# A change to a kernel

A Trainium2 kernel in raw Bass. Each change is traced through the code before it is run; then its result is given, and at the end why.

## The inputs

From the reference program:

~~~python
kernel_name = 'mk_decoder_preln_d1_seqx_r8_d85b9a'
~~~

The reference program's inputs, by name, type and shape:

~~~text
x: float32 [16, 56, 128]
ctx_1024: float32 [16, 1500, 128]
fside_BxS2_0: float32 [16, 1500]
L0_attn_qkv_w: float32 [384, 128]
L0_attn_qkv_b: float32 [384]
L0_attn_proj_w: float32 [128, 128]
L0_attn_proj_b: float32 [128]
L0_xattn_Wq: float32 [128, 128]
L0_xattn_Wk: float32 [128, 128]
L0_xattn_Wv: float32 [128, 128]
L0_xattn_Wo: float32 [128, 128]
L0_ffn_Wg: float32 [128, 32]
L0_ffn_W1: float32 [32, 128, 64]
L0_ffn_W2: float32 [32, 64, 128]
L0_ffn_W3: float32 [32, 128, 64]
L0_ffn_Ws1: float32 [128, 128]
L0_ffn_Ws2: float32 [128, 128]
L0_ffn_Ws3: float32 [128, 128]
~~~

## The kernel

This version passes the check below. Parts that the changes do not touch are left out, as marked.

~~~python
from contextlib import ExitStack
import numpy as np
import concourse.bass as bass
from concourse import mybir
from concourse.alu_op_type import AluOpType as ALU
F32 = mybir.dt.float32
F16 = mybir.dt.float16
U32 = mybir.dt.uint32
ACT = mybir.ActivationFunctionType
AX = mybir.AxisListType
B, S, D, H = 16, 56, 128, 16
HD = D // H
NKEY, KT = 1500, 12
KP = NKEY // KT
T = B * S
TT = T // 128
G = 4
HG = H // G
ROWS = 98
BIG = 32768.0
TWO_BIGS = float(np.array([BIG, BIG], np.float16).view(np.float32)[0])
SQ = float(HD) ** 0.5
SCALE = 1.0 / SQ
VW = H * (HD + 1)
NE, TOPK, HE = 32, 4, 64
CAP = 4 * T * TOPK // NE
NP = NE // 2
NW = 4
CH = NKEY // 3
NCH = 24
EPS = 1e-5
HALF = T // 2
NFIRST, NREST = 4, 4 * (G - 1)
# ... lines 34 to 43 stand in the diff
    return not isinstance(r, int) or EARLY <= 3 * r + c < B
def used(r, c, use):
    return (prep_live if use[0] in "TKV" else live)(r, c + OFFSET[use[0]])
def misc_index(r, c, use):
    i = 3 * r + c if isinstance(r, int) else c
    n = BEFORE_LOOP + sum(used(0, j, u) for j in range(-2, i) for u in MISC)
# ... lines 50 to 63 stand in the diff
def chunks(s):
    return [(1, 6 + 2 * s + j) if s < 9 else (2, 2 * (s - 9) + j) for j in range(2)]
def build(nc, x_d, ctx_d, bias_d, qkv_w, qkv_b, proj_w, proj_b, wq, wk, wv, wo,
          wg, w1, w2, w3, ws1, ws2, ws3, out_d):
    with ExitStack() as stack:
        sb = lambda n, s, d: stack.enter_context(nc.sbuf_tensor(n, s, d))
        sem = lambda n: stack.enter_context(nc.semaphore(n))
        ident = sb("ident", [128, 128], F32)
        identh = sb("identh", [128, 128], F16)
        grp = sb("grp", [128, G, HG], F32)
        headmask = sb("headmask", [128, HG], F32)
# ... lines 75 to 77 left out
        ones_h = sb("ones_h", [128, 128], F16)
        before = sb("before", [128, 128], F16)
        pairsel = sb("pairsel", [64, NP, 2, HE], F16)
        expert_no = sb("expert_no", [128, NE], F32)
        wnat = sb("wnat", [128, 8, 128], F32)
        wt32 = sb("wt32", [128, 2, 128], F32)
        wt1 = sb("wt1", [128, 8, 128], F16)
        wt2 = sb("wt2", [128, 8, 128], F16)
        wg_sb = sb("wg_sb", [128, NE], F32)
        bq = sb("bq", [128, 2], F32)
        bv = sb("bv", [S, D], F32)
        bp = sb("bp", [128, D], F32)
        xs = sb("xs", [128, TT, D], F32)
        xn = sb("xn", [128, TT, D], F32)
# ... lines 92 to 95 left out
        xt1 = sb("xt1", [128, T], F16)
# ... lines 97 to 100 left out
        qs = sb("qs", [SELF_ROWS, B, H, S], F16)
        late = sb("late", [128, 2, T], F32)
        qd = [late[:].rearrange("p a t -> p (a t)").bitcast(F16).rearrange("p (b h q) -> p b h q", b=B, h=HG),
# ... lines 104 to 109 left out
        ch = [sb(f"ch{n}", [128, 2, KT, D], F16) for n in range(3)]
        ct = sb("ct", [128, 2, KT, 128], F16)
        k12 = sb("k12", [128, 2, NKEY], F16)
# ... lines 113 to 115 left out
        bh32 = sb("bh32", [KP, B, KT], F32)
        bres = sb("bres", [KP, B, KT], F32)
        brow = sb("brow", [KT, B, KP], F16)
        p = [sb(f"p{n}", [128, H * S], F32) for n in range(2)]
        mx = sb("mx", [112, 8, 3], F32)
        mcol = sb("mcol", [112, 8], F32)
        mrow = sb("mrow", [8, 112], F16)
        mself = sb("mself", [112, B, 8], F32)
        mrow_self = sb("mrow_self", [128, 112], F16)
        osb = sb("osb", [128, 224], F32)
        rec = sb("rec", [S, 4, 4], F32)
        tok = sb("tok", [128, D], F32)
        flat = lambda t, d, n, o=0: t[:].rearrange("p a b -> p (a b)").bitcast(d)[:, o:o + n]
        wf = [flat(ks[1], F32, 384, 384 * n).rearrange("p (a b) -> p a b", a=3) for n in range(NW)]
        wh = [flat(ks[1], F16, 512, 768 * NW + 512 * n).rearrange("p (a b) -> p a b", a=4) for n in range(NW)]
# ... lines 131 to 144 left out
        chosen_h = flat(ks[2], F16, 224).rearrange("p (j e) -> p j e", e=NE)
        gpair = flat(ks[2], F16, 448, 256).rearrange("p (j e) -> p j e", e=64)
        gt = flat(ks[2], F16, T, 1024)[0:64]
        ps = stack.enter_context(nc.psum_tensor("ps", [128, 8, 512], F32))
# ... lines 149 to 155 stand in the diff
        const_ok = sem("const_ok")
        big_ok = sem("big_ok")
# ... lines 158 to 163 stand in the diff
        wt1_ok = sem("wt1_ok")
        wt2_ok = sem("wt2_ok")
        ln_step = sem("ln_step")
        rstd_ok = sem("rstd_ok")
# ... lines 168 to 174 left out
        q2_ok = sem("q2_ok")
        ks1_ok = sem("ks1_ok")
        ks2_ok = sem("ks2_ok")
        qd_ok = [sem(f"qd_ok{n}") for n in range(2)]
        qs_ok = [sem(f"qs_ok{n}") for n in range(2)]
# ... lines 180 to 184 left out
        mself_ok = sem("mself_ok")
        mselft_psum = sem("mselft_psum")
        mselfr_ok = sem("mselfr_ok")
        mself_row = sem("mself_row")
        st_done = sem("st_done")
# ... lines 190 to 195 stand in the diff
        o_psum = sem("o_psum")
        xb_ok = sem("xb_ok")
        x_ok = sem("x_ok")
        bias_step = sem("bias_step")
        bt_psum = sem("bt_psum")
        brow_ok = sem("brow_ok")
# ... lines 202 to 204 left out
        k1_ok = sem("k1_ok")
# ... lines 206 to 213 left out
        o_clear = sem("o_clear")
# ... lines 215 to 232 left out
        out_ok = sem("out_ok")
        XA, XB = (0, 512), (512, T)
        SELF_W, CROSS_W = 0, 4
        def split_matmul(out, a1, a2, b1, b2):
# ... lines 237 to 258 stand in the diff
                    return
                if not isinstance(r, int) or 3 * r + c >= 3:
                    sp.wait_ge(ch_ok, 3 * r + c - 2)
                else:
                    sp.wait_ge(ctx_clear, 1)
                sp.dma_start(ctx[c % 3][0:KP], ctx_d[3 * r + c].rearrange("(p t) d -> p t d", t=KT)
# ... lines 265 to 283 stand in the diff
                                     ).then_inc((rest_ok if g else first_ok)[n], 16)
            sp.wait_ge(ks2_ok, 2)
            for g in range(G):
# ... lines 287 to 293 stand in the diff
                key_stacks(0, c)
            sp.wait_ge(mselfr_ok, 1)
# ... lines 296 to 308 stand in the diff
                                 ).then_inc(qsb_ok[n], 16)
                if prep_live(r, c + 2):
                    key_stacks(r, c + 2)
                if live(r, c + 1):
# ... lines 313 to 320 stand in the diff
            for c in (1, 2, 3, 4):
                iteration(4, c)
            def load_experts(n, a, b_, c_):
                for k, w in enumerate((a, b_, c_)):
                    dst = wf[n][:, k, :]
                    sp.dma_start(dst.rearrange("p (e h) -> p e h", e=2) if k < 2 and len(w.shape) == 3 else dst, w
                                 ).then_inc(we_loaded[n], 16)
            sp.wait_ge(st_done, B + KT * (B - 2))
# ... lines 329 to 332 left out
            def load_pair(u, n):
                if not isinstance(u, int) or u >= NW:
                    sp.wait_ge(y_done, 2 * (u - NW) + 2)
# ... lines 336 to 338 left out
            with sp.Fori(1, NP // NW, 1) as r:
# ... lines 340 to 343 left out
            sp.wait_ge(res_ok, 1)
            sp.dma_start(outv[:, 0:4], xs[:, 0:4]).then_inc(out_ok, 16)
            sp.wait_ge(res_ok, 2)
            sp.dma_start(outv[:, 4:7], xs[:, 4:7]).then_inc(out_ok, 16)
            sp.wait_ge(out_ok, 32)
        @block.gpsimd
        def _(pool):
# ... lines 351 to 359 left out
            step(memset(ident[:], 0.0))
            step(select(out=ident[:], in_=ident[:], compare_op=ALU.not_equal, fill=1.0, base=0,
                        pattern=[[-1, 128]], channel_multiplier=1))
            nc.gpsimd.tensor_copy(identh[:], ident[:]).then_inc(ident_ok, 1)
            step(select(out=grp[:], in_=grp[:], compare_op=ALU.is_ge, fill=0.0, base=0,
                        pattern=[[-32, G], [-HD, HG]], channel_multiplier=1))
            select(out=grp[:], in_=grp[:], compare_op=ALU.is_ge, fill=0.0, base=HD - 1,
                   pattern=[[32, G], [HD, HG]], channel_multiplier=-1).then_inc(grp_ok, 1)
# ... lines 368 to 374 left out
                nc.gpsimd.tensor_tensor(rstd[:], veps[:], mhalf[:], ALU.pow).then_inc(rstd_ok, 1)
            def split_ctx(r, c):
                if not live(r, c):
                    return
# ... lines 379 to 386 stand in the diff
                nc.gpsimd.tensor_tensor(ch[n][:, 1], ctx[n][:], ch[n][:, 0], ALU.subtract).then_inc(ch_ok, 1)
            rstd_of(0)
            pool.wait_ge(rstd_ok, 1)
            step(memset(ks[2][96:ROWS].rearrange("p g k -> p (g k)").bitcast(F32), TWO_BIGS))
# ... lines 391 to 394 left out
            for n in range(3):
                last = memset(qsb[n][96:97], BIG)
# ... lines 397 to 412 left out
            for row0 in (0, 32):
                last = select(out=pairsel[:], in_=pairsel[:], compare_op=ALU.not_equal, fill=1.0, base=-row0,
                              pattern=[[-2, NP], [-1, 2], [0, HE]], channel_multiplier=1)
                if row0 == 0:
# ... lines 417 to 426 left out
            def split_experts(u, n, it):
                pool.wait_ge(we_loaded[n], 48 * (it + 1))
                if not isinstance(u, int) or u >= NW:
                    pool.wait_ge(h_psum, 2 * (u - NW) + 2)
                nc.gpsimd.tensor_tensor(wh[n][:, 0:2], wf[n][:, 0:2], zero[:].to_broadcast([128, 2, 128]), ALU.add
                                        ).then_inc(wh_step, 1)
                pool.wait_ge(wh_step, u + 1)
                nc.gpsimd.tensor_tensor(wh[n][:, 2:4], wf[n][:, 0:2], wh[n][:, 0:2], ALU.subtract
# ... lines 435 to 440 left out
                    split_experts(NW * r + n, n, r)
            split_experts(NP, 0, NP // NW)
        @block.tensor
# ... lines 444 to 450 stand in the diff
                last.then_inc(wt_psum, 1)
            def transpose_norm(n):
                for half, (a, z) in enumerate((XA, XB)):
                    pe.wait_ge(xn_ok, TT * n + z // 128)
                    for j in range(a // 128, z // 128):
                        last = tr(ps[:, 2 + half, 128 * j - a:128 * j - a + 128], xn[:, j], ident[:])
                    last.then_inc(xt_psum, 1)
            def project(weight, banks, done):
                for half in range(2):
                    cols = slice(HALF * half, HALF * half + HALF)
# ... lines 461 to 497 stand in the diff
                    if not (isinstance(r, int) and r == 0):
                        pe.wait_ge(mself_ok, b - 3)
                    for pair in range(8):
                        last = mm(ps[0:112, k, S * pair:S * pair + S],
# ... lines 502 to 519 stand in the diff
                for quad in range(4):
                    mm(obank[32 * quad:32 * quad + 27, 0:168], vt[0:keys, 27 * quad:27 * quad + 27],
                       pt[0:keys, 168 * quad:168 * quad + 168], start=first, stop=last_, skip_group_check=True)
                for quad in range(4):
                    done = mm(obank[32 * quad:32 * quad + 9, 168:224], vt[0:keys, 108 + 9 * quad:117 + 9 * quad],
                              pt[0:keys, 672 + S * quad:672 + S * quad + S], start=False, stop=last_,
                              skip_group_check=True)
                done.then_inc(pv_done, 1)
            def pick_heads():
                for k in range(4):
                    last = mm(misc[0:S, 36 * k:36 * k + 36], osb[:, S * k:S * k + S],
                              pick[:, k % 3].rearrange("p a b -> p (a b)"), start=True, stop=True)
                last.then_inc(misc_done, 1)
            def self_step(r, c):
                j, k = 2 * r + c, c % 2
                if self_live(r, c):
                    tokens = bass.ds(S * j, S)
                    if not (isinstance(r, int) and j < 2):
                        pe.wait_ge(exp_done, j - 1)
                    for g in range(G):
                        last = mm(sbank[k][0:S, g // 2, 224 * (g % 2):224 * (g % 2) + 224],
                                  kself[0:SELF_ROWS, g, tokens],
                                  qs[0:SELF_ROWS, bass.ds(j, 1), HG * g:HG * g + HG, :].rearrange("p o h q -> p (o h q)"),
                                  start=True, stop=True)
                    last.then_inc(st_done, 1)
                    if not (isinstance(r, int) and j < 2):
                        pe.wait_ge(vself_ok, j - 1)
                    mm(mbank[k][0:S, 0:D], xt1[:, tokens], wt1[:, SELF_W + 2], start=True, stop=False)
                    mm(mbank[k][0:S, 0:D], xt1[:, tokens], wt2[:, SELF_W + 2], start=False, stop=False)
                    mm(mbank[k][0:S, 0:D], xt2[:, tokens], wt1[:, SELF_W + 2], start=False, stop=True
                       ).then_inc(vself_psum, 1)
                if self_live(r, c - 3):
                    pe.wait_ge(misc_read, self_index(r, c, "tr"))
                    tr(misc[:, 0:128], tok[:], ident[:]).then_inc(misc_done, 1)
# ... lines 554 to 559 left out
                if self_live(r, c - 2):
                    pe.wait_ge(misc_read, self_index(r, c, "sel"))
# ... lines 562 to 572 left out
            def out_project(n):
                for half, (a, z) in enumerate((XA, XB)):
# ... lines 575 to 578 left out
            pe.wait_ge(misc_read, BEFORE_LOOP)
# ... lines 580 to 582 left out
            project(CROSS_W, 4, q_psum)
            def max_chunk(r, c, off, k):
                b, n = 3 * r + c + off, (c + off) % 3
                pair, part = k // 3, k % 3
# ... lines 587 to 591 left out
                if not (isinstance(r, int) and NCH * b + k < 2):
                    pe.wait_ge(mx_read, NCH * b + k - 1)
                mm(mbank[k % 2][0:112, 0:CH], qsb[n][0:ROWS - 1, 2 * pair:2 * pair + 2].rearrange("p h q -> p (h q)"),
                   ks[n][0:ROWS - 1, pair // 2, CH * part:CH * part + CH], start=True, stop=True).then_inc(mx_psum, 1)
            def pv_tile(r, c, t):
# ... lines 597 to 604 stand in the diff
                for s in range(KT):
                    use = MISC[s]
                    if used(r, c, use):
                        if use[0] in "TKV":
                            prepare[use[0]](r, c + 2, int(use[1]))
                        else:
                            pe.wait_ge(misc_read, misc_index(r, c, use))
                        if use == "sel":
                            pe.wait_ge(o_read, B + 3 * r + c)
                            pick_heads()
                        elif use == "tr":
                            tr(misc[:, 0:128], tok[:], ident[:]).then_inc(misc_done, 1)
                        elif use == "mt":
                            pe.wait_ge(mcol_ok, 3 * r + c + 2)
                            tr(misc[0:8, 0:112], mcol[:], ident[0:112, 0:112]).then_inc(misc_done, 1)
                    if live(r, c):
                        if s == 0:
                            pe.wait_ge(mrow_in[c % 3], 16 * (r + c // 3 + 1))
                        pe.wait_ge(exp_done, B + KT * (3 * r + c) + s - 1)
                        for g in range(G):
                            last = mm(sbank[s % 2][0:KP, g // 2, 224 * (g % 2):224 * (g % 2) + 224],
                                      ks[c % 3][0:ROWS, g, KP * s:KP * s + KP],
                                      qsb[c % 3][0:ROWS, HG * g:HG * g + HG].rearrange("p h q -> p (h q)"),
                                      start=True, stop=True)
                        last.then_inc(st_done, 1)
                    if s == 0 and live(r, c - 1):
                        pv_tile(r, c - 1, KT - 1)
                    if s > 0 and live(r, c):
                        pv_tile(r, c, s - 1)
                    for off, k in chunks(s):
                        if live(r, c + off):
                            max_chunk(r, c, off, k)
# ... lines 637 to 643 left out
            pe.wait_ge(misc_read, misc_index(4, 4, "tr") + 1)
# ... lines 645 to 701 left out
            for half, (a, z) in enumerate((XA, XB)):
                pe.wait_ge(yt_ok, 2)
                for j in range(a // 128, z // 128):
                    last = tr(ps[:, half, 128 * j - a:128 * j - a + 128], yt[:, 128 * j:128 * j + 128], ident[:])
                last.then_inc(yt_psum, 1)
        @block.scalar
        def _(act):
            A = nc.scalar.activation
            for half in range(2):
                act.wait_ge(wt_psum, half + 1)
                src = ps[:, half, :].rearrange("p (n e) -> p n e", n=4)
                A(wt32[:, half], src[:, 3], ACT.Copy)
                A(wt1[:, 4 * half:4 * half + 4], src, ACT.Copy).then_inc(wt1_ok, 1)
            def norm_out(n):
                for half, (a, z) in enumerate((XA, XB)):
                    act.wait_ge(xt_psum, 2 * n + half + 1)
                    if n == 2:
                        A(xt32[:, a:z], ps[:, 2 + half, 0:z - a], ACT.Copy)
                    A(xt1[:, a:z], ps[:, 2 + half, 0:z - a], ACT.Copy).then_inc(xt1_ok, 1)
            def second_queries(n):
                act.wait_ge(q2_ok, 2 * n + 2)
                act.wait_ge(mask_ok, 1)
                if n:
                    for k in range(2):
                        act.wait_ge(qs_ok[k], 12 * 16)
                for k, (a, z) in enumerate(((0, QCUT), (QCUT, B))):
                    for h in range(HG):
# ... lines 729 to 735 stand in the diff
                  bias=bq[:, 1:2]).then_inc(ks1_ok, 1)
            for half in range(2):
                act.wait_ge(q_psum, half + 1)
# ... lines 739 to 770 stand in the diff
                    act.wait_ge(st_done, j + 1)
                    if not (isinstance(r, int) and j < 2):
                        act.wait_ge(pv_done, j - 1)
                    A(p[k][0:S].rearrange("p (a c) -> p a c", a=2), sbank[k][0:S, :, 0:448], ACT.Exp,
                      scale=SCALE).then_inc(exp_done, 1)
                if self_live(r, c - 3):
                    act.wait_ge(misc_done, self_index(r, c, "tr") + 1)
                    A(attn[:, bass.ds(S * (j - 3), S)], misc[:, 0:S], ACT.Copy).then_inc(misc_read, 1)
                if self_live(r, c - 1):
                    act.wait_ge(pv_done, j)
                    if self_live(r, c - 2):
                        act.wait_ge(misc_done, self_index(r, c, "sel") + 1)
                    A(osb[:], obank[:, 0:224], ACT.Copy).then_inc(o_read, 1)
# ... lines 784 to 792 left out
            for half in range(2):
                act.wait_ge(q_psum, 2 + half + 1)
                A(q1[:, HALF * half:HALF * half + HALF], ps[:, 4 + half, 0:HALF], ACT.Copy).then_inc(q1_ok, 1)
            second_queries(1)
            act.wait_ge(bias_step, 3)
            def iteration(r, c):
                i = 3 * r + c
                for s in range(KT):
                    use = MISC[s]
                    if used(r, c, use):
                        if use[0] in "KV":
                            take[use[0]](r, c + 2, int(use[1]))
                        elif use == "tr":
                            act.wait_ge(misc_done, misc_index(r, c, use) + 1)
                            A(attn[:, bass.ds(S * (i - 1), S)], misc[:, 0:S], ACT.Copy).then_inc(misc_read, 1)
                        elif use == "mt":
                            act.wait_ge(misc_done, misc_index(r, c, use) + 1)
                            A(mrow[:], misc[0:8, 0:112], ACT.Copy, scale=1.0 / BIG).then_inc(misc_read, 1)
                    if live(r, c):
                        tile = B + KT * i + s
                        act.wait_ge(st_done, tile + 1)
                        act.wait_ge(pv_done, tile - 1)
                        A(p[s % 2][0:KP].rearrange("p (a c) -> p a c", a=2), sbank[s % 2][0:KP, :, 0:448],
                          ACT.Exp, scale=SCALE,
                          bias=bres[:, bass.ds(i, 1), s:s + 1].rearrange("p o t -> p (o t)")).then_inc(exp_done, 1)
                    if s == 0 and live(r, c - 1):
                        act.wait_ge(pv_done, B + KT * i)
                        A(osb[:], obank[:, 0:224], ACT.Copy).then_inc(o_read, 1)
# ... lines 821 to 829 left out
            A(prob, logit, ACT.Exp).then_inc(rt_exp, 1)
            def silu(u, half):
# ... lines 832 to 835 left out
                A(act_sb[half], ps[:, 3 * half, 0:HALF], ACT.Silu).then_inc(silu_ok, 1)
# ... lines 837 to 841 left out
            for half in range(2):
                act.wait_ge(y_done, 2 * NP + 1 + half)
                A(yt[:, HALF * half:HALF * half + HALF], ps[:, 6 + half, 0:HALF], ACT.Copy).then_inc(yt_ok, 1)
        @block.vector
        def _(dve):
            V = nc.vector
            def norm(n):
# ... lines 849 to 858 left out
                for j in range(TT):
                    V.tensor_scalar(xn[:, j], xs[:, j], mv[:, j, 0:1], rstd[:, j:j + 1],
                                    ALU.subtract, ALU.mult).then_inc(xn_ok, 1)
            def norm_out(n):
                for half, (a, z) in enumerate((XA, XB)):
                    dve.wait_ge(xt1_ok, 2 * n + half + 1)
                    V.tensor_tensor(xt2[:, a:z], ps[:, 2 + half, 0:z - a], xt1[:, a:z], ALU.subtract
                                    ).then_inc(xt2_ok, 1)
            def first_queries(n):
                dve.wait_ge(q1_ok, 2 * n + 2)
                dve.wait_ge(mask_ok, 1)
                if n:
                    for k in range(2):
                        dve.wait_ge(qs_ok[k], 12 * 16)
                for k, (a, z) in enumerate(((0, QCUT), (QCUT, B))):
                    shape = [128, z - a, HG, S]
                    V.tensor_tensor(qd[0][:, a:z],
                                    q1[:].rearrange("p (b o q) -> p b o q", b=B, o=1)[:, a:z].to_broadcast(shape),
                                    headmask[:].rearrange("p (a h b) -> p a h b", a=1, b=1).to_broadcast(shape),
                                    ALU.mult).then_inc(qd_ok[k], 1)
# ... lines 879 to 882 left out
            for half in range(2):
                dve.wait_ge(wt1_ok, half + 1)
                V.tensor_tensor(wt2[:, 4 * half:4 * half + 4], ps[:, half, :].rearrange("p (n e) -> p n e", n=4),
                                wt1[:, 4 * half:4 * half + 4], ALU.subtract).then_inc(wt2_ok, 1)
            norm_out(0)
            dve.wait_ge(bias_loaded, 16)
            V.tensor_scalar(bh[:], bcol[:], SQ / BIG, None, ALU.mult).then_inc(bias_step, 1)
            dve.wait_ge(bias_step, 1)
            V.tensor_copy(bh32[:], bh[:]).then_inc(bias_step, 1)
            dve.wait_ge(bias_step, 2)
# ... lines 893 to 899 stand in the diff
                V.scalar_tensor_tensor(k12[:, 1, cols], ps[:, half, 0:HALF], bq[:, 1:2], k12[:, 0, cols],
                                       ALU.add, ALU.subtract).then_inc(ks2_ok, 1)
            for half in range(2):
                cols = slice(HALF * half, HALF * half + HALF)
                dve.wait_ge(q1_ok, half + 1)
                V.scalar_tensor_tensor(q2[:, cols], ps[:, 4 + half, 0:HALF], bq[:, 0:1], q1[:, cols],
# ... lines 906 to 918 stand in the diff
                    b = 4 * r + k
                    dve.wait_ge(mself_psum, b + 1)
                    V.tensor_reduce(mself[:, bass.ds(b, 1), :].rearrange("p o k -> p (o k)"),
                                    ps[0:112, k, 0:8 * S].rearrange("p (k s) -> p k s", k=8),
                                    axis=AX.X, op=ALU.max, negate=True).then_inc(mself_ok, 1)
# ... lines 924 to 937 stand in the diff
                part = misc[0:S, 0:144].rearrange("p (k a e) -> p k a e", k=4, a=4)
                V.reciprocal(rec[:], part[:, :, :, HD]).then_inc(norm_step, 1)
                dve.wait_ge(norm_step, batches + 1)
                V.tensor_tensor(tok[0:S, 0:96].rearrange("p (a k e) -> p k a e", a=4, k=3), part[:, 0:3, :, 0:HD],
                                rec[:, 0:3, :].rearrange("p k (a o) -> p k a o", o=1).to_broadcast([S, 3, 4, HD]),
                                ALU.mult)
                V.tensor_tensor(tok[0:S, 96:128].rearrange("p (a e) -> p a e", a=4), part[:, 3, :, 0:HD],
                                rec[:, 3, :].rearrange("p (a o) -> p a o", o=1).to_broadcast([S, 4, HD]),
                                ALU.mult).then_inc(misc_read, 1)
            def self_step(r, c):
                j, k = 2 * r + c, c % 2
                if self_live(r, c):
                    dve.wait_ge(vself_psum, j + 1)
                    if not (isinstance(r, int) and j < 2):
                        dve.wait_ge(pv_done, j - 1)
                    V.tensor_tensor(v[2][0:S, k].rearrange("p (h e) -> p h e", h=H)[:, :, 0:HD],
                                    mbank[k][0:S, 0:D].rearrange("p (h e) -> p h e", h=H),
                                    bv[:].rearrange("p (h e) -> p h e", h=H), ALU.add).then_inc(vself_ok, 1)
                if self_live(r, c - 2):
                    dve.wait_ge(misc_done, self_index(r, c, "sel") + 1)
                    normalize(j - 2)
            dve.wait_ge(ones_ok, 1)
            dve.wait_ge(brow_ok, 1)
# ... lines 961 to 968 left out
            def add_to_x(first_bank, source, before, done, start):
                for half, (a, z) in enumerate(((0, 4), (4, TT))):
# ... lines 971 to 979 left out
            for half in range(2):
                cols = slice(HALF * half, HALF * half + HALF)
                dve.wait_ge(q1_ok, 2 + half + 1)
                V.tensor_tensor(q2[:, cols], ps[:, 4 + half, 0:HALF], q1[:, cols], ALU.subtract).then_inc(q2_ok, 1)
            first_queries(1)
            def iteration(r, c):
                i = 3 * r + c
                for s in range(KT):
                    use = MISC[s]
                    if used(r, c, use):
                        if use[0] in "TK":
                            take[use[0]](r, c + 2, int(use[1]))
                        elif use == "sel":
                            dve.wait_ge(misc_done, misc_index(r, c, use) + 1)
                            normalize(B + i - 1)
                    for off, k in chunks(s):
                        if not live(r, c + off):
                            continue
                        b = i + off
                        dve.wait_ge(mx_psum, NCH * b + k + 1)
                        if k == 0 and not (isinstance(r, int) and b == 0):
                            dve.wait_ge(mcol_ok, b)
                        V.tensor_reduce(mx[:, k // 3, k % 3:k % 3 + 1], mbank[k % 2][0:112, 0:CH],
                                        axis=AX.X, op=ALU.max).then_inc(mx_read, 1)
                        if k == NCH - 1:
                            dve.wait_ge(mx_read, NCH * (b + 1))
                            V.tensor_reduce(mcol[:], mx[:], axis=AX.X, op=ALU.max, negate=True).then_inc(mcol_ok, 1)
# ... lines 1007 to 1054 left out
            V.tensor_copy(gt, ps[0:64, 5, :].bitcast(F16)[:, 0:T]).then_inc(gt_ok, 1)
# ... lines 1056 to 1081 left out
    (x, ctx, bias, qkv_w, qkv_b, proj_w, proj_b, wq, wk, wv, wo, wg, w1, w2, w3, ws1, ws2, ws3) = args
# ... lines 1083 to 1085 left out
~~~

## The check

Each version is built for the chip and then run in the instruction-level simulator with its race detector on. The run must end, and the outputs must be finite and agree with the reference within bounds. A version can fail by a data race, a semaphore race, a deadlock, NaN or inf, wrong values, a read of memory that it has not written, or a refusal by the build. The simulator fills memory that was never written with NaN and refuses most reads of bytes that still belong to an earlier tile. The race detector takes semaphore waits and drains, with what follows from them, as order. Queue order serves between TensorE's matmuls and transposes, except in the row-tile case below; on another engine it does not order a compute instruction's write after an earlier compute instruction's read, whatever the distance. It also counts as data races, when nothing orders them, two engines on one PSUM bank and 32-partition quadrant, reads included; two matmuls from different row tiles of one tiling mode into one bank and quadrant; and two Pool instructions in which different Q7 cores both read or both write the same 16 partitions, the cores being counted from each operand's start partition. A wait on an engine's compute instruction covers its earlier compute instructions. Most reads of SBUF or PSUM bytes last written under another tensor's name are refused, padding included.

## Change 1, to the kernel above

~~~diff
--- before.py
+++ after.py
@@ -34,10 +34,10 @@
 QCUT = 4
 SELF_ROWS = 97
 EARLY = 2
-PREP = ["T0", "K0", "T1", "K1", "T2", "K2", "V0", "V1", "V2"]
+PREP = ["T0", "T1", "T2", "K0", "K1", "K2", "V0", "V1", "V2"]
 MISC = ["T0", "K0", "T1", "K1", "T2", "K2", "sel", "V0", "V1", "V2", "mt", "tr"]
 OFFSET = {"T": 2, "K": 2, "V": 2, "s": -1, "t": -1, "m": 1}
-BEFORE_LOOP = EARLY * len(PREP) + 2 * B
+BEFORE_LOOP = 2 * B
 def live(r, c):
     return not isinstance(r, int) or 0 <= 3 * r + c < B
 def prep_live(r, c):
@@ -50,14 +50,14 @@
     n += [u for u in MISC if used(0, i, u)].index(use)
     return n if isinstance(r, int) else n + 3 * len(MISC) * r
 def batch_index(r, c, use):
-    if isinstance(r, int) and 3 * r + c < EARLY:
-        return len(PREP) * (3 * r + c) + PREP.index(use)
     return misc_index(r, c - 2, use)
+def early(r, c):
+    return isinstance(r, int) and 3 * r + c < EARLY
 def self_uses(j):
     return [u for u, lag in (("tr", 3), ("sel", 2)) if 0 <= j - lag < B]
 def self_index(r, c, use):
     j = 2 * r + c if isinstance(r, int) else c
-    n = EARLY * len(PREP) + sum(len(self_uses(k)) for k in range(j)) + self_uses(j).index(use)
+    n = sum(len(self_uses(k)) for k in range(j)) + self_uses(j).index(use)
     return n if isinstance(r, int) else n + 2 * 2 * r
 def self_live(r, c):
     return not isinstance(r, int) or 0 <= 2 * r + c < B
@@ -149,7 +149,6 @@
         sbank = [ps[:, 0:2, :], ps[:, 2:4, :]]
         mbank = [ps[:, 4, :], ps[:, 5, :]]
         misc = ps[:, 6, :]
-        misch = misc.bitcast(F16)
         obank = ps[:, 7, :]
         ident_ok = sem("ident_ok")
         grp_ok = sem("grp_ok")
@@ -158,6 +157,7 @@
         const_step = sem("const_step")
         mask_ok = sem("mask_ok")
         w_loaded = sem("w_loaded")
+        b_loaded = sem("b_loaded")
         x_loaded = sem("x_loaded")
         bias_loaded = sem("bias_loaded")
         wt_psum = sem("wt_psum")
@@ -190,6 +190,8 @@
         exp_done = sem("exp_done")
         pv_done = sem("pv_done")
         o_read = sem("o_read")
+        prep_psum = sem("prep_psum")
+        prep_read = {u: sem(f"prep_read{u}") for u in "TKV"}
         misc_done = sem("misc_done")
         misc_read = sem("misc_read")
         norm_step = sem("norm_step")
@@ -237,22 +239,31 @@
             nc.tensor.matmul(out, a1, b1, start=True, stop=False)
             nc.tensor.matmul(out, a1, b2, start=False, stop=False)
             return nc.tensor.matmul(out, a2, b1, start=False, stop=True)
+        def use_filled(r, c, use):
+            if early(r, c):
+                return prep_psum, len(PREP) * (3 * r + c) + PREP.index(use) + 1
+            return misc_done, batch_index(r, c, use) + 1
+        def use_read(r, c, use):
+            if early(r, c):
+                return prep_read[use[0]], 3 * (3 * r + c) + int(use[1]) + 1
+            return misc_read, batch_index(r, c, use) + 1
+        def use_bank(r, c, j):
+            return ps[:, (6, 4, 5)[j], :] if early(r, c) else misc
         block = stack.enter_context(nc.Block())
         @block.sync
         def _(sp):
             sp.dma_start(xs[:], x_d.rearrange("b s d -> (b s) d").rearrange("(j p) d -> p j d", p=128)
                          ).then_inc(x_loaded, 16)
-            for n in range(3):
-                sp.dma_start(wnat[:, n, :], qkv_w[n * 128:(n + 1) * 128, :]).then_inc(w_loaded, 16)
+            sp.dma_start(wnat[:, 0:3, :], qkv_w.rearrange("(n p) d -> p n d", n=3)).then_inc(w_loaded, 16)
             for n, w in enumerate((proj_w, wq, wk, wv, wo)):
                 sp.dma_start(wnat[:, 3 + n, :], w).then_inc(w_loaded, 16)
             qb = qkv_b.rearrange("(n p a) -> n p a", n=3, a=1)
             for n in range(2):
-                sp.dma_start(bq[:, n:n + 1], qb[n]).then_inc(w_loaded, 16)
+                sp.dma_start(bq[:, n:n + 1], qb[n]).then_inc(b_loaded, 16)
             row = lambda a: a.rearrange("(o n) -> o n", o=1)
-            sp.dma_start(bv[:], row(qkv_b[256:384]).to_broadcast([S, D])).then_inc(w_loaded, 16)
-            sp.dma_start(bp[:], row(proj_b).to_broadcast([128, D])).then_inc(w_loaded, 16)
-            sp.dma_start(wg_sb[:], wg).then_inc(w_loaded, 16)
+            sp.dma_start(bv[:], row(qkv_b[256:384]).to_broadcast([S, D])).then_inc(b_loaded, 16)
+            sp.dma_start(bp[:], row(proj_b).to_broadcast([128, D])).then_inc(b_loaded, 16)
+            sp.dma_start(wg_sb[:], wg).then_inc(b_loaded, 16)
             sp.dma_start(bcol[:], bias_d.rearrange("b (p t) -> p b t", t=KT)).then_inc(bias_loaded, 16)
             def load_ctx(r, c):
                 if not live(r, c):
@@ -265,19 +276,19 @@
                              ).then_inc(ctx_loaded[c % 3], 16)
             for c in range(3):
                 load_ctx(0, c)
-            def query_stacks(n):
-                for k, (a, z) in enumerate(((0, QCUT), (QCUT, B))):
-                    sp.wait_ge(qd_ok[k], 5 * n + 5)
-                    for g in range(G):
-                        for row0, part in ((0, 0), (32, 0), (64, 1)):
-                            sp.dma_start(qs[row0:row0 + 32, a:z, HG * g:HG * g + HG, :],
-                                         qd[part][32 * g:32 * g + 32, a:z]).then_inc(qs_ok[k], 16)
+            def query_stacks(n, k):
+                a, z = ((0, QCUT), (QCUT, B))[k]
+                sp.wait_ge(qd_ok[k], 5 * n + 5)
+                for g in range(G):
+                    for row0, part in ((0, 0), (32, 0), (64, 1)):
+                        sp.dma_start(qs[row0:row0 + 32, a:z, HG * g:HG * g + HG, :],
+                                     qd[part][32 * g:32 * g + 32, a:z]).then_inc(qs_ok[k], 16)
             def key_stacks(r, c):
                 n, b = c % 3, 3 * r + c
                 for g in range(G):
                     sp.dma_start(ks[n][96:97, g, :].rearrange("o (t k) -> o t k", t=KT),
                                  brow[:, bass.ds(b, 1), :]).then_inc((rest_ok if g else first_ok)[n], 16)
-                sp.wait_ge(misc_read, batch_index(r, c, "K2") + 1)
+                sp.wait_ge(*use_read(r, c, "K2"))
                 for g in range(G):
                     for row0, part in ((0, 0), (32, 1), (64, 0)):
                         sp.dma_start(ks[n][row0:row0 + 32, g, :], k12[32 * g:32 * g + 32, part, :]
@@ -287,7 +298,8 @@
                 for row0, part in ((0, 0), (32, 1), (64, 0)):
                     sp.dma_start(kself[row0:row0 + 32, g, :], k12[32 * g:32 * g + 32, part, 0:T]
                                  ).then_inc(kself_ok, 16)
-            query_stacks(0)
+            query_stacks(0, 0)
+            query_stacks(0, 1)
             sp.wait_ge(brow_ok, 1)
             sp.wait_ge(big_ok, 1)
             for c in range(EARLY):
@@ -296,13 +308,13 @@
             sp.dma_start(qs[96:97].rearrange("o b (k h) q -> o (b k) (h q)", k=8), mrow_self[:]
                          ).then_inc(mself_row, 16)
             sp.wait_ge(st_done, B)
-            query_stacks(1)
+            query_stacks(1, 0)
             def iteration(r, c):
                 if prep_live(r, c + 3) and (not isinstance(r, int) or 3 * r + c >= 0):
                     load_ctx(r, c + 3)
                 n, b = (c + 2) % 3, 3 * r + c + 2
                 if live(r, c + 2):
-                    sp.wait_ge(qs_ok[isinstance(r, int) and b < QCUT and 0 or 1], 2 * 12 * 16)
+                    sp.wait_ge(qs_ok[0 if isinstance(r, int) and b < QCUT else 1], 2 * 12 * 16)
                     if prep_live(r, c + 2):
                         sp.wait_ge(st_done, B + KT * (b - 2))
                     sp.dma_start(qsb[n][0:96], qs[0:96, bass.ds(b, 1)].rearrange("p o h q -> p (o h) q")
@@ -313,8 +325,10 @@
                     sp.wait_ge(misc_read, misc_index(r, c, "mt") + 1)
                     sp.dma_start(qsb[(c + 1) % 3][97:98].rearrange("o (k h) q -> o k (h q)", k=8), mrow[:]
                                  ).then_inc(mrow_in[(c + 1) % 3], 16)
-            for c in (-2, -1, 0):
+            for c in (-2, -1):
                 iteration(0, c)
+            query_stacks(1, 1)
+            iteration(0, 0)
             with sp.Fori(0, 4, 1) as r:
                 for c in (1, 2, 3):
                     iteration(r, c)
@@ -379,8 +393,10 @@
                 n, b = c % 3, 3 * r + c
                 pool.wait_ge(ctx_loaded[n], 16 * (r + c // 3 + 1))
                 if not isinstance(r, int) or b >= 3:
-                    pool.wait_ge(misc_done, batch_index(r, c - 3, "T2") + 1 if isinstance(r, int)
-                                 else misc_index(r, c - 4, "T0"))
+                    if isinstance(r, int):
+                        pool.wait_ge(*use_filled(r, c - 3, "T2"))
+                    else:
+                        pool.wait_ge(misc_done, misc_index(r, c - 4, "T0"))
                 nc.gpsimd.tensor_tensor(ch[n][:, 0], ctx[n][:], zero[:].to_broadcast([128, KT, D]), ALU.add
                                         ).then_inc(ch_step, 1)
                 pool.wait_ge(ch_step, b + 1)
@@ -444,7 +460,7 @@
         def _(pe):
             mm, tr = nc.tensor.matmul, nc.tensor.transpose
             pe.wait_ge(ident_ok, 1)
-            pe.wait_ge(w_loaded, 13 * 16)
+            pe.wait_ge(w_loaded, 6 * 16)
             for half in range(2):
                 for n in range(4):
                     last = tr(ps[:, half, 128 * n:128 * n + 128], wnat[:, 4 * half + n], ident[:])
@@ -461,37 +477,42 @@
                     split_matmul(ps[:, banks + half, 0:HALF], wt1[:, weight], wt2[:, weight],
                                  xt1[:, cols], xt2[:, cols]).then_inc(done, 1)
             def ctx_transpose(r, c, j):
-                pe.wait_ge(misc_read, batch_index(r, c, f"T{j}"))
+                if not early(r, c):
+                    pe.wait_ge(misc_read, batch_index(r, c, f"T{j}"))
+                elif 3 * r + c:
+                    pe.wait_ge(*use_read(r, c - 1, f"V{j}"))
                 pe.wait_ge(ch_ok, 3 * r + c + 1)
+                bank = use_bank(r, c, j).bitcast(F16)
                 for part in range(2):
                     for t in range(4):
                         o = 512 * part + 128 * t
-                        last = tr(misch[:, o:o + 128], ch[c % 3][:, part, 4 * j + t], identh[:])
-                last.then_inc(misc_done, 1)
+                        last = tr(bank[:, o:o + 128], ch[c % 3][:, part, 4 * j + t], identh[:])
+                last.then_inc(use_filled(r, c, "T0")[0], 1)
             def key_project(r, c, j):
-                pe.wait_ge(misc_read, batch_index(r, c, f"K{j}"))
+                if early(r, c):
+                    pe.wait_ge(*use_read(r, c, f"T{j}"))
+                else:
+                    pe.wait_ge(misc_read, batch_index(r, c, f"K{j}"))
                 c1, c2 = ct[:, 0, 4 * j:4 * j + 4, 0:KP], ct[:, 1, 4 * j:4 * j + 4, 0:KP]
-                out = misc[:, 0:CH].rearrange("p (t k) -> p t k", t=4)
-                split_matmul(out, wt1[:, CROSS_W + 1], wt2[:, CROSS_W + 1], c1, c2).then_inc(misc_done, 1)
+                out = use_bank(r, c, j)[:, 0:CH].rearrange("p (t k) -> p t k", t=4)
+                split_matmul(out, wt1[:, CROSS_W + 1], wt2[:, CROSS_W + 1], c1, c2
+                             ).then_inc(use_filled(r, c, "K0")[0], 1)
             def value_project(r, c, j):
-                pe.wait_ge(misc_read, batch_index(r, c, f"V{j}"))
+                if early(r, c):
+                    pe.wait_ge(*use_read(r, c, f"K{j}"))
+                else:
+                    pe.wait_ge(misc_read, batch_index(r, c, f"V{j}"))
                 for t in range(4):
-                    last = split_matmul(misc[0:KP, 128 * t:128 * t + 128],
+                    last = split_matmul(use_bank(r, c, j)[0:KP, 128 * t:128 * t + 128],
                                         ct[:, 0, 4 * j + t, 0:KP], ct[:, 1, 4 * j + t, 0:KP],
                                         wt1[:, CROSS_W + 2], wt2[:, CROSS_W + 2])
-                last.then_inc(misc_done, 1)
+                last.then_inc(use_filled(r, c, "V0")[0], 1)
             prepare = {"T": ctx_transpose, "K": key_project, "V": value_project}
             transpose_norm(0)
             pe.wait_ge(wt2_ok, 2)
             pe.wait_ge(xt2_ok, 2)
             project(SELF_W + 1, 0, k_psum)
             project(SELF_W, 4, q_psum)
-            pe.wait_ge(bias_step, 2)
-            for b in range(B):
-                last = tr(ps[0:KT, (2, 3, 6, 7)[b // 4], 128 * (b % 4):128 * (b % 4) + KP],
-                          bh32[:, b], ident[0:KP, 0:KP])
-            last.then_inc(bt_psum, 1)
-            pe.wait_ge(brow_ok, 1)
             def self_maxima(r):
                 for k in range(4):
                     b = 4 * r + k
@@ -502,18 +523,29 @@
                                   qs[0:96, bass.ds(b, 1), 2 * pair:2 * pair + 2, :].rearrange("p o h q -> p (o h q)"),
                                   kself[0:96, pair // 2, bass.ds(S * b, S)], start=True, stop=True)
                     last.then_inc(mself_psum, 1)
-            for use in PREP:
+            pe.wait_ge(q2_ok, 2)
+            for use in PREP[0:6]:
                 prepare[use[0]](0, 0, int(use[1]))
+            pe.wait_ge(bias_step, 2)
+            for b in range(B):
+                last = tr(ps[0:KT, (2, 3, 0, 7)[b // 4], 128 * (b % 4):128 * (b % 4) + KP],
+                          bh32[:, b], ident[0:KP, 0:KP])
+            last.then_inc(bt_psum, 1)
+            for use in PREP[6:]:
+                prepare[use[0]](0, 0, int(use[1]))
+            pe.wait_ge(brow_ok, 1)
             pe.wait_ge(kself_ok, 12 * 16)
             pe.wait_ge(qs_ok[0], 12 * 16)
             self_maxima(0)
-            for use in PREP:
+            for use in PREP[0:3]:
                 prepare[use[0]](0, 1, int(use[1]))
             pe.wait_ge(qs_ok[1], 12 * 16)
             with pe.Fori(1, B // 4, 1) as r:
                 self_maxima(r)
+            for use in PREP[3:]:
+                prepare[use[0]](0, 1, int(use[1]))
             pe.wait_ge(mself_ok, B)
-            tr(ps[:, 4, 0:112], mself[:].rearrange("p b k -> p (b k)"), ident[0:112, 0:112]).then_inc(mselft_psum, 1)
+            tr(ps[:, 0, 0:112], mself[:].rearrange("p b k -> p (b k)"), ident[0:112, 0:112]).then_inc(mselft_psum, 1)
             pe.wait_ge(mselfr_ok, 1)
             pe.wait_ge(mself_row, 16)
             def times_v(vt, pt, keys, first, last_):
@@ -597,8 +629,10 @@
                 tile = B + KT * (3 * r + c) + t
                 pe.wait_ge(exp_done, tile + 1)
                 if t == 0:
-                    pe.wait_ge(misc_read, batch_index(r, c, "V2") + 1 if isinstance(r, int)
-                               else misc_index(r, c, "T0"))
+                    if isinstance(r, int):
+                        pe.wait_ge(*use_read(r, c, "V2"))
+                    else:
+                        pe.wait_ge(misc_read, misc_index(r, c, "T0"))
                     pe.wait_ge(o_read, B + 3 * r + c)
                 times_v(v[c % 3][:, t], p[t % 2], KP, t == 0, t == KT - 1)
             def iteration(r, c):
@@ -729,7 +763,7 @@
                         A(qd[1][:, a:z, h, :], q2[:].rearrange("p (b q) -> p b q", b=B)[:, a:z], ACT.Copy,
                           scale=headmask[:, h:h + 1]).then_inc(qd_ok[k], 1)
             norm_out(0)
-            act.wait_ge(w_loaded, 13 * 16)
+            act.wait_ge(b_loaded, 5 * 16)
             for half in range(2):
                 act.wait_ge(k_psum, half + 1)
                 A(k12[:, 0, HALF * half:HALF * half + HALF], ps[:, half, 0:HALF], ACT.Identity,
@@ -739,32 +773,35 @@
                 A(q1[:, HALF * half:HALF * half + HALF], ps[:, 4 + half, 0:HALF], ACT.Identity,
                   bias=bq[:, 0:1]).then_inc(q1_ok, 1)
             second_queries(0)
-            act.wait_ge(bt_psum, 1)
-            for k, bank in enumerate((2, 3, 6, 7)):
-                last = A(brow[:, 4 * k:4 * k + 4, :],
-                         ps[0:KT, bank, :].rearrange("p (b k) -> p b k", b=4)[:, :, 0:KP], ACT.Copy)
-            last.then_inc(brow_ok, 1)
             def take_keys(r, c, j):
-                act.wait_ge(misc_done, batch_index(r, c, f"K{j}") + 1)
+                act.wait_ge(*use_filled(r, c, f"K{j}"))
                 if j == 0:
                     if isinstance(r, int) and 3 * r + c == 0:
                         act.wait_ge(kself_ok, 12 * 16)
                     else:
                         act.wait_ge(first_ok[(c - 1) % 3], 16 * NFIRST * (r + (c - 1) // 3 + 1))
                         act.wait_ge(rest_ok[(c - 1) % 3], 16 * NREST * (r + (c - 1) // 3 + 1))
-                A(k12[:, 0, CH * j:CH * j + CH], misc[:, 0:CH], ACT.Copy).then_inc(k1_ok, 1)
+                A(k12[:, 0, CH * j:CH * j + CH], use_bank(r, c, j)[:, 0:CH], ACT.Copy).then_inc(k1_ok, 1)
             def take_values(r, c, j):
-                act.wait_ge(misc_done, batch_index(r, c, f"V{j}") + 1)
+                act.wait_ge(*use_filled(r, c, f"V{j}"))
                 A(v[c % 3][0:KP, 4 * j:4 * j + 4, :].rearrange("p t (h e) -> p t h e", h=H)[:, :, :, 0:HD],
-                  misc[0:KP, :].rearrange("p (t h e) -> p t h e", t=4, h=H), ACT.Copy).then_inc(misc_read, 1)
+                  use_bank(r, c, j)[0:KP, :].rearrange("p (t h e) -> p t h e", t=4, h=H), ACT.Copy
+                  ).then_inc(use_read(r, c, "V0")[0], 1)
             take = {"K": take_keys, "V": take_values}
+            for use in PREP[3:6]:
+                take[use[0]](0, 0, int(use[1]))
+            act.wait_ge(bt_psum, 1)
+            for k, bank in enumerate((2, 3, 0, 7)):
+                last = A(brow[:, 4 * k:4 * k + 4, :],
+                         ps[0:KT, bank, :].rearrange("p (b k) -> p b k", b=4)[:, :, 0:KP], ACT.Copy)
+            last.then_inc(brow_ok, 1)
             act.wait_ge(ones_ok, 1)
-            for b in range(EARLY):
-                for use in PREP:
-                    if use[0] in "KV":
-                        take[use[0]](0, b, int(use[1]))
+            for use in PREP[6:]:
+                take[use[0]](0, 0, int(use[1]))
+            for use in PREP[3:]:
+                take[use[0]](0, 1, int(use[1]))
             act.wait_ge(mselft_psum, 1)
-            A(mrow_self[:], ps[:, 4, 0:112], ACT.Copy, scale=1.0 / BIG).then_inc(mselfr_ok, 1)
+            A(mrow_self[:], ps[:, 0, 0:112], ACT.Copy, scale=1.0 / BIG).then_inc(mselfr_ok, 1)
             def self_step(r, c):
                 j, k = 2 * r + c, c % 2
                 if self_live(r, c):
@@ -893,7 +930,7 @@
             V.scalar_tensor_tensor(bres[:].rearrange("p b t -> p (b t)"), bh32[:].rearrange("p b t -> p (b t)"),
                                    -BIG / SQ, bcol[:].rearrange("p b t -> p (b t)"), ALU.mult, ALU.add
                                    ).then_inc(bias_step, 1)
-            dve.wait_ge(w_loaded, 13 * 16)
+            dve.wait_ge(b_loaded, 5 * 16)
             for half in range(2):
                 cols = slice(HALF * half, HALF * half + HALF)
                 dve.wait_ge(ks1_ok, half + 1)
@@ -906,13 +943,14 @@
                                        ALU.add, ALU.subtract).then_inc(q2_ok, 1)
             first_queries(0)
             def take_ctx(r, c, j):
-                dve.wait_ge(misc_done, batch_index(r, c, f"T{j}") + 1)
+                dve.wait_ge(*use_filled(r, c, f"T{j}"))
                 V.tensor_copy(ct[:, :, 4 * j:4 * j + 4, :],
-                              misch[:, :].rearrange("p (a t k) -> p a t k", a=2, t=4)).then_inc(misc_read, 1)
+                              use_bank(r, c, j).bitcast(F16).rearrange("p (a t k) -> p a t k", a=2, t=4)
+                              ).then_inc(use_read(r, c, "T0")[0], 1)
             def take_keys(r, c, j):
                 dve.wait_ge(k1_ok, 3 * (3 * r + c) + j + 1)
-                V.tensor_tensor(k12[:, 1, CH * j:CH * j + CH], misc[:, 0:CH],
-                                k12[:, 0, CH * j:CH * j + CH], ALU.subtract).then_inc(misc_read, 1)
+                V.tensor_tensor(k12[:, 1, CH * j:CH * j + CH], use_bank(r, c, j)[:, 0:CH],
+                                k12[:, 0, CH * j:CH * j + CH], ALU.subtract).then_inc(use_read(r, c, "K0")[0], 1)
             take = {"T": take_ctx, "K": take_keys}
             def self_maxima(r):
                 for k in range(4):
@@ -924,14 +962,15 @@
             for n in range(2):
                 V.memset(p[n][:], 0.0)
             V.memset(tok[:], 0.0).then_inc(clear_ok, 1)
-            for b in range(EARLY):
-                for use in PREP:
-                    if use[0] in "TK":
-                        take[use[0]](0, b, int(use[1]))
-                if b == 0:
-                    self_maxima(0)
+            for use in PREP[0:6]:
+                take[use[0]](0, 0, int(use[1]))
+            self_maxima(0)
+            for use in PREP[0:3]:
+                take[use[0]](0, 1, int(use[1]))
             with dve.Fori(1, B // 4, 1) as r:
                 self_maxima(r)
+            for use in PREP[3:6]:
+                take[use[0]](0, 1, int(use[1]))
             V.tensor_tensor(xs[:], xs[:], bp[:].rearrange("p (o d) -> p o d", o=1).to_broadcast([128, TT, D]),
                             ALU.add).then_inc(xb_ok, 1)
             def normalize(batches):
~~~

### Trace

1. The diff, in order.
- PREP is reordered to T,T,T,K,K,K,V,V,V. BEFORE_LOOP drops from 2*9+2*16=50 to 32. `batch_index` and `self_index` lose their early terms, and `early` is added.
- `misch` is removed. The semaphores b_loaded, prep_psum and prep_read{T,K,V} are added.
- `use_filled`, `use_read` and `use_bank` are added; early batches use banks 6, 4, 5 for j=0, 1, 2.
- Sync: qkv_w becomes one DMA, biases count on b_loaded, query_stacks is split by k, and key_stacks waits through use_read.
- Pool: the ctx split waits through use_filled.
- PE: w_loaded 6*16, prep functions on three banks, bias transposes moved into banks 2, 3, 0, 7, mself transpose in bank 0.
- ACT and DVE: takes reordered, waits on b_loaded, brow and mrow_self read bank 0.

2. Load counts. w_loaded gets 1+5 DMAs = 96, and PE waits 6*16 = 96. b_loaded gets 2+1+1+1 = 5 DMAs = 80, and ACT and DVE wait 80. Shape: `qkv_w.rearrange("(n p) d -> p n d", n=3)` gives [128,3,128] against wnat[:,0:3,:]. Rows n*128+p match the old loop. PE used w_loaded 13*16 earlier and so covered wg_sb, bp and bv for later readers. bq is read by ACT and DVE after 80; bv in DVE self_step and bp in the DVE add come after the DVE wait. wg_sb's reader stands in left-out lines; if PE reads it, PE has by then waited on DVE results such as ks2-derived kself_ok (DVE k12 write after b_loaded, ACT likewise), so order follows transitively.

3. misc_index starts. In the loop, early uses no longer touch misc_done. Self phase: 14 sel for j=2..15 and... `sel` is used where 0<=j-2<16 and `tr` where 0<=j-3<16, 16 each, so 32 in all. BEFORE_LOOP = 32 matches. self_index(0,2,"sel") = 0, and PE waits misc_read>=0. The first post-self misc use has index 32.

4. First writes of banks by PE. k_psum uses banks 0,1; q_psum banks 4,5; xt banks 2,3. `pe.wait_ge(q2_ok, 2)` stands before PREP[0:6]. q2_ok 2 is DVE finishing its read of 4,5; DVE waits q1_ok, so ACT's reads of 4,5 are done too. T0 in bank 6: nothing earlier. T1 in 4, T2 in 5 are closed by q2_ok. Each T for batch 0 waits only ch_ok 1 (`elif 3*r+c` is false). prep_psum 1, 2, 3.

5. Does q2_ok reach 2 without PE? DVE's q2 needs q_psum via q1_ok; ks2_ok needs ks1. No PE dependence on a later step. DVE also needs bias_loaded and bias steps first; no cycle.

6. K0, K1, K2 of batch 0: PE waits prep_read T >= j+1 and writes bank (6,4,5)[j]. DVE take_ctx j waits prep_psum j+1. DVE order: first_queries(0), memsets, T0..T2, K0..K2. K fill counts are 4, 5, 6. ACT take K_j waits 4+j, with kself_ok 192 at j=0. kself DMAs need ks2_ok 2: no PE. ACT writes k12 part 0, k1_ok j+1; DVE subtracts and increments prep_read K to j+1. k12 DVE part-1 write after the kself DMA read: it follows k1_ok, which followed kself_ok. Closed.

7. Could PE's K matmuls read ct while DVE writes another j? ct slices are disjoint per j. For batch 1, DVE T_j writes ct[...4j..] after batch-0 K_j and V_j matmuls read it. PE T_j of batch 1 follows in queue order and its prep_psum 10+j is a later matmul-class completion, covering the V reads. Closed.

8. Bias transposes: banks 2, 3, 0, 7. Bank 0: read by ACT (ks1_ok) and DVE (ks2_ok). PE has q2_ok 2, and the DVE instruction incrementing q2_ok follows ks2, with a wait covering earlier ones. Banks 2,3: xt2_ok 2 waited. b//4 = 2 gives bank 0, and ACT's `(2, 3, 0, 7)` agrees. bt_psum 1. ACT waits bt_psum after K0..K2, and PE emits bt after K2 matmul, so no cycle: PE's K matmuls need T reads by DVE only. bias_step 2 is early in DVE.

9. V of batch 0: PE waits prep_read K >= j+1, writes banks. prep_psum 7, 8, 9. ACT then takes V with use_filled 7..9, after brow_ok and ones_ok. prep_read V 1..3. The ACT write to v[0] after the ones clear waits ones_ok, as before.

10. brow_ok wait on PE precedes self_maxima(0), which writes banks 0..3: bank 0,2,3 brow reads are then complete. Bank 1 was read by ks2. mself_psum 1..4 from r=0 Python int; DVE waits them after K2 take. kself_ok 192, qs_ok[0] 192: sync query_stacks(0,0) needs qd_ok[0] 5, made by ACT second_queries(0) (4 heads) plus DVE. ACT order has that before K takes. Fine.

11. Sync order: kself DMAs, query_stacks(0,0), (0,1), brow_ok, big_ok, key_stacks(0,0) (prep_read K >= 3), key_stacks(0,1) (K >= 6). Before key_stacks(0,1), first_ok/rest_ok of slot 0 let ACT take K of batch 1. brow_ok comes from ACT after K0..K2, before it needs anything from key_stacks. No cycle. Count: ACT at (0,1), j=0, waits first_ok[0] 64 and rest_ok[0] 192: one row DMA plus 3 per g gives 4 and 12. Match.

12. Batch 1 T: PE waits prep_read V >= j+1 (use_read(0,0,"V{j}") = j+1) and ch_ok 2. Bank j was last read by ACT's V_j. DVE's earlier reads of it precede V via K. DVE takes T of batch 1 after self_maxima(0): prep_psum 10, 11, 12. PE then waits qs_ok[1] 192 and runs r=1..3 of self_maxima, writing banks 0..3, waiting mself_ok b-3. At b=4 that is 1; DVE has done it. DVE loop r waits mself_psum b+1, in step. Then K of batch 1: prep_read T 4+j, reached since DVE took T before the loop. Fill 13..15. ACT K waits 13..15, k1_ok 4..6; DVE K after the loop, prep_read K 4..6. V: wait K 4+j, fill 16..18, ACT, prep_read V 4..6.

13. Is any of prep_psum's waits a semaphore race? One producer engine, monotone. prep_read T and K come from DVE only, V from ACT only. prep_read per-letter avoids mixed engines. Formula for batch 1: 3*1+j+1 = 4+j. Match.

14. mself transpose: PE waits mself_ok 16, writes bank 0; last reader there was DVE at b=12 (k=0), covered. ACT reads bank 0 after mselft_psum; PE waits mselfr_ok before self steps write sbank[0] = banks 0,1. mbank 4,5: the first self_step writes bank 4 with vself at j=0 with no wait for j<2. Prior readers: bank 4 batch-1 V1 by ACT and bank 5 V2 by ACT, both before mrow_self in ACT order; PE's mselfr_ok wait covers them. DVE's batch-1 K1, K2 reads of 4,5: V matmuls waited prep_read K 5, 6. Closed. Bank 6 first self use `sel` at misc_read>=0: V0 read by ACT covered by mselfr_ok likewise; DVE K0 read covered by the K wait. Bank 7 obank: brow read by ACT, covered by brow_ok.

15. DVE's later readers of misc: normalize waits misc_done self_index+1; PE and ACT order holds. tr waits on misc_read, shared by DVE normalize and ACT tr: chained by PE through every wait.
j=3: uses tr (batch 0) and sel (batch 1). Index sel j=2 → 0; tr j=3 → 1; sel j=3 → 2. tr waits 1, sel waits 2. Dynamic form 4r with two per step: the r=0 base for c is sum over k<c, and each pair of steps adds 4. Match with steady trips from r=0.

16. DVE in the loop: batch_index for c-2 with batch ≥2 gives misc_index(r,c-2). For (0,2): misc_index(0,0,"T0"), i=0: n = 32 + uses of j=-2,-1. At j=-2, T/K/V need prep_live(0,-2+2=0) with 0 < EARLY, false; live(-1)... "mt" offset 1 gives -1, false. At j=-1: mt with batch 0 live, so 1. Index 33. PE's wait for the mt at index 32 fits.

17. Pool split_ctx: static r at b>=3 waits use_filled(0, 0, "T2") for b=3: early, so prep_psum 3 (PREP.index T2 = 2, +1). ch[0] was read by T0..T2 of batch 0: correct under the new order. load_ctx for batch 3 waits ch_ok 3r+c-2 unchanged. With c at r=0, `c-3` when c=3 gives (0,0): r int. Dynamic r uses misc_index(r,c-4,"T0"), whose value is the count before T0 of batch b-2, after T2 of batch b-3. If the first dynamic trip has b-3 in an early batch, misc_done does not certify its reads directly, yet PE order puts those transposes before any misc_done in the loop; for the earliest such b = 4 the index is at least 33, a count reached only by later PE instructions. That holds.

18. pv_tile: static (r, c, "V2") for early batch 0 waits prep_read V 3; dynamic (r,c) waits misc_index(r,c,"T0"), at r=0, c=1 of the Fori: batch 1, misc_read>=misc_index(0,1,T0). It must show v[1] written by batch 1's V2, from ACT. ACT's V2 for batch 1 precedes mrow_self, and PE waited mselfr_ok. Closed. For dynamic key_stacks (r≥0 batch c+2 ≥3) batch_index uses misc_index; unaffected.

19. Sync second round: query_stacks(1,0) needs qd_ok[0] 10, then iterations -2 and -1, then query_stacks(1,1), then (0,0). Iteration(-2): live batch 0 → waits qs_ok[0] 384 (12+12 DMAs, 24*16 = 384). b = 0 < 4. Iteration(-1): batch 1, same. Then `if live(r, c+1)` waits for mt of batch 0: misc_index(0,-1,"mt") + 1 = 33, from ACT after PE max chunks of batch 0.
Could that block on query_stacks(1,1)? PE iteration(-1) needs qsb[0] and ks[0] for batch 0 and, in chunks with off, perhaps batch 1 from qsb[1]; sync issues qsb[1] in iteration(-1) before waiting mt. PE, ACT and DVE need q2/second_queries(1) complete, which require qs_ok[k] 12*16, already done. Nothing in iterations -2 or -1 waits qs_ok[1] 384. Iteration(0,0): batch 2, b<4, qs_ok[0]. Batch 3 at dynamic r=0, c=1 waits qs_ok[1] 384 only, but batch 3 lies in k=0's half. The sync engine already waited qs_ok[0] 384 in iteration -2. Closed.

20. Overwrites: query_stacks(1,1) writes qs[:, 4:16] after st_done 16, still held from earlier. qd k=1 half: qd overlays `late`; its left-out later users come after the loop, and iteration at dynamic r≥0 waits qs_ok[1] 384, so the overlay order is still available through qsb. Row 96 of qs is not touched by stacks.

21. `mself_row` and the PE wait list: removed `pe.wait_ge(brow_ok,1)` before PREP now sits before self_maxima. key_stacks row 96 reads brow after sync's own brow_ok wait. The K-before-brow ACT reorder leaves kself_ok first needed at K0, and kself DMAs precede the brow wait on sync. Closed.

22. Build limits: five new semaphores, b_loaded, prep_psum and three prep_read, add to names already listed; the printed list shows fewer than the 256 on the core, of which some are reserved. A PE transpose of fp16 in bank view: `ps[:, 4, :].bitcast(F16)` is 1024 halfwords, 8 blocks of 128, the same form as misch.

23. Weighing: nothing stands as a fault. The riskiest new access is the batch-0 T1 write to bank 4 beside q1/q2 reads, closed by `pe.wait_ge(q2_ok, 2)`; next is bank 4 in the first self step, closed by `pe.wait_ge(mselfr_ok, 1)`. The forecast is a pass, with residual risk in the left-out lines.

Verdict before the run: it passes the check (chance of passing: 82 in 100).

### Result

The version passed the check.

## Why change 1 passed

A near version failed with a data race:

~~~text
PsumBankConflict: PSUM bank conflict (core 0): PE WRITE(ps) and the earlier DVE WRITE(ps) both use PSUM bank 7, partitions 0-31, and nothing orders them: the earlier instruction is DVE instruction #69 and engine PE is only synchronized with DVE instructions through #67.
Prior Instruction I-5444 : DVE Memset wait:S[brow_ok]>=1 out=[dt.float32@ps_set+3584:[[4096, 128], [1, 224]]] mode=Const constant=0  update:S[o_clear]++1
[cut]
~~~

From that version to this one:

~~~diff
--- before.py
+++ after.py
@@ -546,5 +546,5 @@
                 prepare[use[0]](0, 1, int(use[1]))
             pe.wait_ge(mself_ok, B)
-            tr(ps[:, 7, 0:112], mself[:].rearrange("p b k -> p (b k)"), ident[0:112, 0:112]).then_inc(mselft_psum, 1)
+            tr(ps[:, 0, 0:112], mself[:].rearrange("p b k -> p (b k)"), ident[0:112, 0:112]).then_inc(mselft_psum, 1)
             pe.wait_ge(mselfr_ok, 1)
             pe.wait_ge(mself_row, 16)
@@ -802,5 +802,5 @@
                 take[use[0]](0, 1, int(use[1]))
             act.wait_ge(mselft_psum, 1)
-            A(mrow_self[:], ps[:, 7, 0:112], ACT.Copy, scale=1.0 / BIG).then_inc(mselfr_ok, 1)
+            A(mrow_self[:], ps[:, 0, 0:112], ACT.Copy, scale=1.0 / BIG).then_inc(mselfr_ok, 1)
             def self_step(r, c):
                 j, k = 2 * r + c, c % 2
~~~

The sensitive place is the bank of the one-off transpose of `mself`. It used bank 4 before; early preparation now uses bank 4 for T1, K1 and V1, and no wait printed between batch 1's V1 and the transpose covers ACT's read of it.

`tr(ps[:, 0, 0:112], mself[:]...` uses bank 0 instead. Its last users there are PE's `self_maxima` at b=12 and the DVE reduction of it, and `pe.wait_ge(mself_ok, B)` with B=16 covers that reduction. ACT's earlier `brow` reads of bank 0 are covered by `pe.wait_ge(brow_ok, 1)`. ACT then reads bank 0 after `mselft_psum`, and PE resumes only after `mselfr_ok`.

The near version put both the transpose and ACT's read in bank 7. There DVE instruction #69, a Memset of 224 columns that waits `brow_ok` and raises `o_clear`, clears `obank`. The message says PE is synchronized with DVE only through #67, so `mself_ok` and the preparation waits do not reach #69. The message does not name the PE instruction; it is likely the transpose, the only line besides ACT's read that differs.

The deciding rule comes from the check and the message: two engines on one PSUM bank and quadrant need an order. The Trainium skill's PSUM page also calls such an overlap a hardware error. The near version was not run on a chip.

The trace in hindsight. The forecast was right. Step 14 decided it: bank 0's last reader before the transpose is DVE at b=12, and `mself_ok` 16 covers it, while `mselfr_ok` guards the later writes. Step 3 says "14 sel for j=2..15"; the condition `0 <= j - lag < B` gives 16, j=2..17, as its own next words say. The total of 32 stands. Step 14 closes bank 7 with ACT's `brow` read alone and never names the DVE Memset of `obank`; that instruction is in left-out lines, and the wait that orders it before `times_v` is not printed either. Step 2 on `wg_sb` and step 20 on `late` also rested on left-out lines. The pass settles those doubts for the simulator only.

To carry over. When a one-off PSUM use moves to another bank, list every engine's last access to that bank, clearing memsets included, and check that a wait the writer already made reaches each of them.
